# Four-layer graph network: a dense pass over chunks, plus edge-row passes

A Trainium2 kernel in raw Bass, and a series of changes to it. Each change is traced through the code, then its result is given.

`dense` handles the rows in chunks of C = 500, and its loop overlaps the back of chunk c with the front of chunk c + 1. The tensor engine transposes into `pF`, forms the skip product in `pG`, and runs 16 weight groups per chunk through the two-slot PSUM buffer `ring`, which the scalar engine evacuates with bias and activation. The vector engine adds biases and normalises through `ln_vector`, while Pool computes the reciprocal deviations in `ln_pool` and part of the front's elementwise work. The sync engine loads `xr` and stores `o`. Each engine follows its own program, and semaphores counted per chunk, per group or per normalisation round order the shared buffers; further functions treat the rows that edges touch.

## The inputs

The reference program's inputs, by name, type and shape:

~~~text
x: float32 [20000, 256]
src: int32 [5000]
dst: int32 [5000]
edge_attr_64: float32 [5000, 64]
L0_gnn_Wq: float32 [256, 256]
L0_gnn_bq: float32 [256]
L0_gnn_Wk: float32 [256, 256]
L0_gnn_bk: float32 [256]
L0_gnn_Wv: float32 [256, 256]
L0_gnn_bv: float32 [256]
L0_gnn_Wskip: float32 [256, 256]
L0_gnn_bskip: float32 [256]
L0_gnn_gamma: float32 [256]
L0_gnn_beta_ln: float32 [256]
L1_gnn_W: float32 [256, 256]
L1_gnn_W_e: float32 [64, 256]
L1_gnn_att_src: float32 [8, 32]
L1_gnn_att_dst: float32 [8, 32]
L1_gnn_att_edge: float32 [8, 32]
L1_gnn_bias: float32 [256]
L1_gnn_gamma: float32 [256]
L1_gnn_beta: float32 [256]
L2_gnn_W_in: float32 [256, 256]
L2_gnn_b_in: float32 [256]
L2_gnn_W_agg: float32 [3, 256, 256]
L2_gnn_W_self: float32 [3, 256, 256]
L2_gnn_b_hid: float32 [3, 256]
L2_gnn_W_out: float32 [256, 256]
L2_gnn_b_out: float32 [256]
L3_gnn_W1: float32 [256, 512]
L3_gnn_b1: float32 [512]
L3_gnn_W2: float32 [512, 512]
L3_gnn_b2: float32 [512]
L3_gnn_W3: float32 [512, 256]
L3_gnn_b3: float32 [256]
~~~

## The kernel

This version passes the check below. Parts that the changes do not touch are left out, as marked.

~~~python
from contextlib import ExitStack
import concourse.bass as bass
from concourse import mybir
F32 = mybir.dt.float32
I32 = mybir.dt.int32
U32 = mybir.dt.uint32
BF16 = mybir.dt.bfloat16
ALU = mybir.AluOpType
ACT = mybir.ActivationFunctionType
AX = mybir.AxisListType
P = 128
R = 125
J = 4
C = R * J
D = 256
DB = D // P
EPS = 1e-5
BIG = 1e30
def rows_of(table, n):
    return table[bass.ds(n * C, C), :].rearrange("(j p) d -> p j d", p=R)
def wide(row, j=J):
    return row.unsqueeze(1).broadcast_to([row.shape[0], j, row.shape[1]])
def wait(e, s, value):
    e.wait_ge(s, value)
    e.nop(nofuse=True)
def transposes(e, K, out, rows, blocks, width=P):
    for k in range(blocks):
        for j in range(J):
            last = e.transpose(out[0:width, k, j * R:(j + 1) * R],
                               rows[:, j, k * width:(k + 1) * width], K["ident"][0:R, 0:R])
    return last
def product_T(e, out, w, m, xT, blocks, first=True, last=True):
    for k in range(blocks):
        mm = e.matmul(out, w[:, k, m * P:(m + 1) * P], xT[:, k, :],
                      start=first and k == 0, stop=last and k == blocks - 1)
    return mm
def product_rows(e, out, w, xT, blocks, aggT=None, ident=None):
    for j in range(J):
        if aggT is None:
            for k in range(blocks):
                mm = e.matmul(out[0:R, j, :], xT[:, k, j * R:(j + 1) * R], w[:, k, :],
                              start=k == 0, stop=k == blocks - 1)
        else:
            for m in range(DB):
                half = out[0:R, j, m * P:(m + 1) * P]
                for k in range(blocks):
                    e.matmul(half, xT[:, k, j * R:(j + 1) * R], w[:, k, m * P:(m + 1) * P],
                             start=k == 0, stop=False)
                mm = e.matmul(half, aggT[:, m, j * R:(j + 1) * R], ident[:, :], start=False, stop=True)
    return mm
def agg_rows(e, out, aggT, ident):
    for j in range(J):
        for k in range(DB):
            mm = e.transpose(out[0:R, j, k * P:(k + 1) * P], aggT[:, k, j * R:(j + 1) * R], ident[:, :])
    return mm
def ln_vector(e, K, L, t, src, dst):
    for j in range(J):
        ins = e.bn_stats(L["stats"][:, j, :], src[:, j, :])
    ins.then_inc(L["s_stats"], 1)
    wait(e, L["s_stats"], t)
    for j in range(J):
        ins = e.bn_aggr(L["mv"][:, j, :], L["stats"][:, j, :])
    ins.then_inc(L["s_var"], 1)
    e.wait_ge(L["s_rstd"], t)
    for j in range(J):
        ins = e.tensor_scalar(dst[:, j, :], src[:, j, :], L["mv"][:, j, 0:1], L["rstd"][:, j:j + 1],
                              ALU.subtract, ALU.mult)
    return ins
def ln_pool(e, K, L, t):
    wait(e, L["s_var"], t)
    e.tensor_scalar(L["vare"][:, :], L["mv"][:, :, 1], EPS, None, ALU.add).then_inc(L["s_vare"], 1)
    e.wait_ge(L["s_vare"], t)
    e.tensor_tensor(L["rstd"][:, :], L["vare"][:, :], K["mhalf"][:, :], ALU.pow).then_inc(L["s_rstd"], 1)
def ln_buffers(sb, sem, name):
    return dict(
        stats=sb(f"{name}_stats", [R, J, 6]), mv=sb(f"{name}_mv", [R, J, 2]),
        vare=sb(f"{name}_vare", [R, J]), rstd=sb(f"{name}_rstd", [R, J]),
        s_stats=sem(f"{name}_s_stats"), s_var=sem(f"{name}_s_var"),
        s_vare=sem(f"{name}_s_vare"), s_rstd=sem(f"{name}_s_rstd"))
def scopes(nc, ctx, name):
    def sb(n, s, d=F32):
        return ctx.enter_context(nc.sbuf_tensor(f"{name}_{n}", s, d))
    def ps(n, s, d=F32):
        return ctx.enter_context(nc.psum_tensor(f"{name}_{n}", s, d))
    sems = []
    def sem(n):
        sems.append(nc.alloc_semaphore(name=f"{name}_{n}"))
        return sems[-1]
    def done():
        if sems:
            nc.clear_and_free_semaphores(sems)
            nc.all_engine_barrier()
    ctx.callback(done)
    return sb, ps, sem
def load_constants(nc, K, A):
    mats = {"Wq": A["L0_gnn_Wq"], "Wk": A["L0_gnn_Wk"], "Wv": A["L0_gnn_Wv"], "Wskip": A["L0_gnn_Wskip"],
# ... lines 97 to 103 left out
    for l in range(3):
        cols[f"b_hid{l}"] = A["L2_gnn_b_hid"][l]
    rows = {"bskip": A["L0_gnn_bskip"], "gamma0": A["L0_gnn_gamma"], "beta0": A["L0_gnn_beta_ln"],
            "bias1": A["L1_gnn_bias"], "gamma1": A["L1_gnn_gamma"], "beta1": A["L1_gnn_beta"],
            "b_out": A["L2_gnn_b_out"], "b3": A["L3_gnn_b3"]}
# ... lines 109 to 117 left out
    with ExitStack() as ctx:
# ... lines 119 to 122 left out
        def _(e):
            for n, m in mats.items():
                e.dma_start(K[n][:, :, :], m.rearrange("(k p) n -> p k n", p=P)).then_inc(s_w, 16)
            for n, m in cols.items():
                e.dma_start(K[n][:, :], m.rearrange("(k p) -> p k", p=P),
                            allow_slow_non_contiguous=True).then_inc(s_w, 16)
            for n, m in rows.items():
                e.dma_start(K[n][:, :], m.unsqueeze(0).broadcast_to([R, m.shape[0]])).then_inc(s_w, 16)
            e.wait_ge(s_w, 16 * (len(mats) + len(cols) + len(rows)))
        @block.gpsimd
        def _(e):
            e.memset(K["mhalf"][:, :], -0.5)
            e.memset(K["ident"][:, :], 0.0).then_inc(s_i0, 1)
            e.wait_ge(s_i0, 1)
            e.affine_select(out=K["ident"][:, :], in_=K["ident"][:, :], compare_op=ALU.not_equal, fill=1.0,
                            base=0, pattern=[[-1, P]], channel_multiplier=1).then_inc(s_i1, 1)
def dense(nc, K, A, N):
    chunks = N // C
    RING = 2
    with ExitStack() as ctx:
        sb, ps, sem = scopes(nc, ctx, "dense")
        xr, xb, u = sb("xr", [R, J, D]), sb("xb", [R, J, D]), sb("u", [R, J, D])
        v = sb("v", [R, J, D])
        x1, x2, x3 = sb("x1", [R, J, D]), sb("x2", [R, J, D]), sb("x3", [R, J, D])
        t3, o, z = sb("t3", [R, J, D]), sb("o", [R, J, D]), sb("z", [R, J, D])
        xT, x2T, x3T = sb("xT", [P, DB, C]), sb("x2T", [P, DB, C]), sb("x3T", [P, DB, C])
        h = [sb(f"h{i}", [P, DB, C]) for i in range(2)]
        g1, g2 = sb("g1", [P, 2 * DB, C]), sb("g2", [P, 2 * DB, C])
        pF = ps("pF", [P, DB, 512])
        pG = ps("pG", [P, J, D])
        pO = ps("pO", [P, J, D])
        ring = ps("ring", [P, RING, 512])
        LF, LB = ln_buffers(sb, sem, "front"), ln_buffers(sb, sem, "back")
        s_x, s_xT, s_xTc, s_skip = sem("s_x"), sem("s_xT"), sem("s_xTc"), sem("s_skip")
        s_u, s_g, s_n0, s_xb0, s_ga0, s_t0 = (sem("s_u"), sem("s_g"), sem("s_n0"), sem("s_xb0"),
                                              sem("s_ga0"), sem("s_t0"))
        s_x1, s_y, s_xb1, s_n1, s_ga1, s_t1 = (sem("s_x1"), sem("s_y"), sem("s_xb1"), sem("s_n1"),
                                               sem("s_ga1"), sem("s_t1"))
        s_x2, s_x2T, s_x2Tc = sem("s_x2"), sem("s_x2T"), sem("s_x2Tc")
        s_mm, s_ev = sem("s_mm"), sem("s_ev")
        s_o, s_oa, s_ob, s_x3, s_x3T, s_x3Tc = (sem("s_o"), sem("s_oa"), sem("s_ob"), sem("s_x3"),
                                                sem("s_x3T"), sem("s_x3Tc"))
        s_z, s_za, s_zr, s_zb, s_out, s_st = (sem("s_z"), sem("s_za"), sem("s_zr"), sem("s_zb"),
                                              sem("s_out"), sem("s_st"))
        s_out0 = sem("s_out0")
        groups = [(K["W_in"], x2T, DB, m, K["b_in"], h[0], False) for m in range(DB)]
        for l in range(3):
            groups += [(K[f"Wself{l}"], h[l % 2], DB, m, K[f"b_hid{l}"], h[(l + 1) % 2], True)
                       for m in range(DB)]
        hL = h[1]
        G2 = len(groups)
        groups += [(K["W1"], x3T, DB, m, K["b1"], g1, True) for m in range(2 * DB)]
        groups += [(K["W2"], g1, 2 * DB, m, K["b2"], g2, True) for m in range(2 * DB)]
        G = len(groups)
        block = ctx.enter_context(nc.Block())
        @block.sync
        def _(e):
            e.dma_start(xr[:], rows_of(A["x"], 0)).then_inc(s_x, 16)
            with e.Fori(0, chunks - 1) as c:
                wait(e, s_t0, c + 1)
                e.dma_start(xr[:], rows_of(A["x"], c + 1)).then_inc(s_x, 16)
                wait(e, s_out, c + 1)
                e.dma_start(rows_of(A["out"], c), o[:]).then_inc(s_st, 16)
            e.wait_ge(s_out, chunks)
            e.dma_start(rows_of(A["out"], chunks - 1), o[:]).then_inc(s_st, 16)
            e.wait_ge(s_st, 16 * chunks + 1)
        def pe_front_x(e, c):
            wait(e, s_x, 16 * c + 16)
            transposes(e, K, pF, xr, DB).then_inc(s_xT, 1)
        def pe_front_skip(e, c):
            wait(e, s_xTc, c + 1)
            product_rows(e, pG, K["Wskip"], xT, DB).then_inc(s_skip, 1)
        def pe_front_x2(e, c):
            wait(e, s_x2, c + 1)
            transposes(e, K, pF, x2, DB).then_inc(s_x2T, 1)
        def pe_group(e, c, g):
            w, xin, nb, m, _, _, _ = groups[g]
            first_of_layer = g == 0 or groups[g - 1][1] is not xin
            wait(e, s_ev, c * G + (RING + g if first_of_layer else g + 1))
            product_T(e, ring[:, g % RING, 0:C], w, m, xin, nb).then_inc(s_mm, 1)
        def pe_back_1(e, c):
            wait(e, s_x2Tc, c + 1)
            for g in range(G2):
                pe_group(e, c, g)
            wait(e, s_ev, c * G + G2 + RING)
            product_rows(e, pO, K["W_out"], hL, DB).then_inc(s_o, 1)
        def pe_back_2(e, c):
            wait(e, s_x3, c + 1)
            transposes(e, K, pF, x3, DB).then_inc(s_x3T, 1)
            wait(e, s_x3Tc, c + 1)
            for g in range(G2, G):
                pe_group(e, c, g)
            wait(e, s_ev, c * G + G + RING)
            product_rows(e, pO, K["W3"], g2, 2 * DB).then_inc(s_z, 1)
        @block.tensor
        def _(e):
            pe_front_x(e, 0)
            pe_front_skip(e, 0)
            pe_front_x2(e, 0)
            with e.Fori(0, chunks - 1) as c:
                pe_back_1(e, c)
                pe_front_x(e, c + 1)
                pe_front_skip(e, c + 1)
                pe_back_2(e, c)
                pe_front_x2(e, c + 1)
            pe_back_1(e, chunks - 1)
            pe_back_2(e, chunks - 1)
        def act_evac(e, c, g):
            _, _, _, m, bias, out, relu = groups[g]
            e.wait_ge(s_mm, c * G + g + 1)
            e.activation(out[:, m, :], ring[:, g % RING, 0:C], ACT.Relu if relu else ACT.Identity,
                         bias=bias[:, m:m + 1]).then_inc(s_ev, 1)
        def act_front_x(e, c):
            e.wait_ge(s_xT, c + 1)
            e.activation(xT[:, :, :], pF[:, :, 0:C], ACT.Copy).then_inc(s_xTc, 1)
        def act_gelu(e, c):
            e.wait_ge(s_u, c + 1)
            e.activation(v[:, :, :], u[:, :, :], ACT.Gelu).then_inc(s_g, 1)
        def act_front_x2(e, c):
            e.wait_ge(s_x2T, c + 1)
            e.activation(x2T[:, :, :], pF[:, :, 0:C], ACT.Copy).then_inc(s_x2Tc, 1)
        @block.scalar
        def _(e):
            e.sem_inc(s_ev, RING)
            act_front_x(e, 0)
            act_gelu(e, 0)
            act_front_x2(e, 0)
            def act_back_1(c):
                for g in range(G2):
                    act_evac(e, c, g)
            def act_back_2(c):
                e.wait_ge(s_x3T, c + 1)
                e.activation(x3T[:, :, :], pF[:, :, 0:C], ACT.Copy).then_inc(s_x3Tc, 1)
                for g in range(G2, G):
                    act_evac(e, c, g)
            def act_final(c):
                e.wait_ge(s_za, c + 1)
                e.activation(z[:, :, :], z[:, :, :], ACT.Relu).then_inc(s_zr, 1)
            with e.Fori(0, chunks - 1) as c:
                act_back_1(c)
                act_front_x(e, c + 1)
                act_gelu(e, c + 1)
                act_back_2(c)
                act_final(c)
                act_front_x2(e, c + 1)
            act_back_1(chunks - 1)
            act_back_2(chunks - 1)
            act_final(chunks - 1)
        def dve_front_u(e, c):
            e.drain()
            e.wait_ge(s_skip, c + 1)
            e.tensor_tensor(u[:, :, :], pG[0:R, :, :], wide(K["bskip"][:, :]), ALU.add).then_inc(s_u, 1)
        def dve_front(e, c):
            e.drain()
            e.wait_ge(s_g, c + 1)
            ln_vector(e, K, LF, 4 * c + 1, v, u).then_inc(s_n0, 1)
            e.wait_ge(s_t0, c + 1)
            ln_vector(e, K, LF, 4 * c + 2, u, x1).then_inc(s_x1, 1)
            e.wait_ge(s_y, c + 1)
            ln_vector(e, K, LF, 4 * c + 3, u, v).then_inc(s_n1, 1)
            e.wait_ge(s_t1, c + 1)
            ln_vector(e, K, LF, 4 * c + 4, v, x2).then_inc(s_x2, 1)
        def dve_back_1(e, c):
            e.drain()
            e.wait_ge(s_o, c + 1)
            e.tensor_tensor(t3[:, :, :], pO[0:R, :, :], wide(K["b_out"][:, :]), ALU.add).then_inc(s_oa, 1)
            e.wait_ge(s_oa, c + 1)
            e.tensor_tensor(t3[:, :, :], t3[:, :, :], x2[:, :, :], ALU.add).then_inc(s_ob, 1)
            e.wait_ge(s_ob, c + 1)
            ln_vector(e, K, LB, 2 * c + 1, t3, x3).then_inc(s_x3, 1)
        def dve_back_2(e, c):
            e.drain()
            e.wait_ge(s_z, c + 1)
            e.tensor_tensor(z[:, :, :], pO[0:R, :, :], wide(K["b3"][:, :]), ALU.add).then_inc(s_za, 1)
            e.wait_ge(s_zr, c + 1)
            e.tensor_tensor(t3[:, :, :], z[:, :, :], x3[:, :, :], ALU.add).then_inc(s_zb, 1)
            e.wait_ge(s_zb, c + 1)
            ln_vector(e, K, LB, 2 * c + 2, t3, z).then_inc(s_out0, 1)
        @block.vector
        def _(e):
            dve_front_u(e, 0)
            dve_front(e, 0)
            with e.Fori(0, chunks - 1) as c:
                dve_back_1(e, c)
                dve_front_u(e, c + 1)
                dve_front(e, c + 1)
                dve_back_2(e, c)
            dve_back_1(e, chunks - 1)
            dve_back_2(e, chunks - 1)
        @block.gpsimd
        def _(e):
            e.sem_inc(s_st, 1)
            def pool_front(c):
                e.drain()
                e.wait_ge(s_x, 16 * c + 16)
                e.tensor_tensor(xb[:, :, :], xr[:, :, :], wide(K["beta0"][:, :]), ALU.add).then_inc(s_xb0, 1)
                ln_pool(e, K, LF, 4 * c + 1)
                e.wait_ge(s_n0, c + 1)
                e.tensor_tensor(u[:, :, :], u[:, :, :], wide(K["gamma0"][:, :]), ALU.mult).then_inc(s_ga0, 1)
                e.wait_ge(s_ga0, c + 1)
                e.wait_ge(s_xb0, c + 1)
                e.tensor_tensor(u[:, :, :], u[:, :, :], xb[:, :, :], ALU.add).then_inc(s_t0, 1)
                ln_pool(e, K, LF, 4 * c + 2)
                e.wait_ge(s_x1, c + 1)
                e.tensor_tensor(u[:, :, :], x1[:, :, :], wide(K["bias1"][:, :]), ALU.add).then_inc(s_y, 1)
                e.tensor_tensor(xb[:, :, :], x1[:, :, :], wide(K["beta1"][:, :]), ALU.add).then_inc(s_xb1, 1)
                ln_pool(e, K, LF, 4 * c + 3)
                e.wait_ge(s_n1, c + 1)
                e.tensor_tensor(v[:, :, :], v[:, :, :], wide(K["gamma1"][:, :]), ALU.mult).then_inc(s_ga1, 1)
                e.wait_ge(s_ga1, c + 1)
                e.wait_ge(s_xb1, c + 1)
                e.tensor_tensor(v[:, :, :], v[:, :, :], xb[:, :, :], ALU.add).then_inc(s_t1, 1)
                ln_pool(e, K, LF, 4 * c + 4)
            def pool_out(c):
                e.wait_ge(s_out0, c + 1)
                wait(e, s_st, 16 * c + 1)
                e.tensor_copy(o[:, :, :], z[:, :, :]).then_inc(s_out, 1)
            pool_front(0)
            with e.Fori(0, chunks - 1) as c:
                ln_pool(e, K, LB, 2 * c + 1)
                pool_front(c + 1)
                ln_pool(e, K, LB, 2 * c + 2)
                pool_out(c)
            ln_pool(e, K, LB, 2 * (chunks - 1) + 1)
            ln_pool(e, K, LB, 2 * (chunks - 1) + 2)
            pool_out(chunks - 1)
TILES = 40
U = 8
FAR = 1 << 17
def column_loop(e, K, body):
    with e.Fori(0, TILES // U) as i:
        body(i)
def rank_edges(nc, K, A, name, key, table):
    E = key.shape[0]
    with ExitStack() as ctx:
        sb, ps, sem = scopes(nc, ctx, name)
        keyI, keyF = sb("keyI", [R, E], I32), sb("keyF", [R, E])
        count, before = sb("count", [R, 2 * E]), sb("before", [R, 2 * E], BF16)
        less = sb("less", [R, E], BF16)
        srcC, dstC, keyC = sb("srcC", [R, TILES], I32), sb("dstC", [R, TILES], I32), sb("keyC", [R, TILES])
        rank, rankU = sb("rank", [R, TILES]), sb("rankU", [R, TILES], U32)
        pay = sb("pay", [R, TILES, 4], I32)
        idx8, pay8 = sb("idx8", [R, U], U32), sb("pay8", [R, U, 4], I32)
        s_ld, s_count, s_pos, s_rank, s_c8, s_sc = (sem("s_ld"), sem("s_count"), sem("s_pos"),
                                                    sem("s_rank"), sem("s_c8"), sem("s_sc"))
        block = ctx.enter_context(nc.Block())
        @block.sync
        def _(e):
            e.dma_start(keyI[:], key.unsqueeze(0).broadcast_to([R, E])).then_inc(s_ld, 16)
            for c, a in ((srcC, A["src"]), (dstC, A["dst"])):
                e.dma_start(c[:], a.rearrange("(t p) -> p t", p=R), allow_slow_non_contiguous=True)\
                    .then_inc(s_ld, 16)
        @block.vector
        def _(e):
            e.wait_ge(s_ld, 48)
            e.tensor_copy(keyF[:], keyI[:])
            e.tensor_copy(keyC[:], (srcC if key is A["src"] else dstC)[:])
            e.wait_ge(s_pos, 1)
            e.tensor_copy(pay[:, :, 0], srcC[:])
            e.tensor_copy(pay[:, :, 1], dstC[:])
            e.wait_ge(s_count, 1)
            e.tensor_scalar(before[:], count[:], float(E), 0.5, ALU.is_lt, ALU.mult)
            e.drain()
            with e.Fori(0, TILES) as t:
# ... lines 387 to 392 left out
        def _(e):
# ... lines 394 to 396 left out
            e.iota(count[:], pattern=[[1, 2 * E]], base=0, channel_multiplier=-1,
                   allow_small_or_imprecise_dtypes=True).then_inc(s_count, 1)
            e.wait_ge(s_rank, 1)
            def body(i):
# ... lines 401 to 419 left out
        def _(e):
            for i in range(2):
                e.dma_start(rows[i][:], S["edges"][i].rearrange("(t p) w -> p t w", p=R)).then_inc(s_ld, 16)
            e.wait_ge(s_z, 1)
            e.dma_start(S["nodes"].rearrange("(p a) w -> p (a w)", p=R), zero[:]).then_inc(s_st, 16)
            e.wait_ge(s_Tc, 1)
            for i in range(2):
                e.dma_start(S["key"][i], keyT[i][:]).then_inc(s_st, 16)
            e.wait_ge(s_st, 48)
        @block.vector
        def _(e):
            e.memset(zero[:], 0.0).then_inc(s_z, 1)
            e.wait_ge(s_ld, 32)
            for i in range(2):
                e.tensor_copy(K["srcF"][i][:], rows[i][:, :, 0])
                e.tensor_copy(K["dstF"][i][:], rows[i][:, :, 1])
                e.tensor_copy(K["srcU"][i][:], rows[i][:, :, 0])
                last = e.tensor_copy(K["dstU"][i][:], rows[i][:, :, 1])
            last = e.tensor_copy(K["ordU"][:], rows[0][:, :, 2])
            last.then_inc(s_col, 1)
            e.wait_ge(s_T, 1)
            for i in range(2):
                last = e.tensor_copy(keyT[i][:], pk[0:TILES, i, 0:R])
            last.then_inc(s_Tc, 1)
        @block.tensor
        def _(e):
            e.wait_ge(s_col, 1)
            e.transpose(pk[0:TILES, 0, 0:R], K["dstF"][0][:], K["ident"][0:R, 0:R])
            e.transpose(pk[0:TILES, 1, 0:R], K["srcF"][1][:], K["ident"][0:R, 0:R]).then_inc(s_T, 1)
def load_segments(nc, K, name, S, i, seg):
    E = K["E"]
# ... lines 451 to 456 left out
        def _(e):
            e.dma_start(keyB[:], S["key"][i].rearrange("t p -> (t p)").unsqueeze(0).broadcast_to([P, E]))\
                .then_inc(s_ld, 16)
        @block.vector
        def _(e):
            e.memset(seg[:, 0:1], 0.0)
            e.memset(seg[:, E:E + 1], 0.0)
            e.wait_ge(s_ld, 16)
            e.tensor_tensor(seg[:, 1:E], keyB[:, 1:E], keyB[:, 0:E - 1], ALU.is_equal)
def node_maps(nc, K, A, S):
    E, N = K["E"], K["N"]
    with ExitStack() as ctx:
# ... lines 469 to 493 left out
        def _(e):
# ... lines 495 to 497 left out
            for i in range(2):
                if i:
                    e.wait_ge(s_c, 1)
                e.tensor_tensor_scan(cnt[:], seg[i][:, 0:E], one[:, 0:1].broadcast_to([P, E]), 0.0,
                                     ALU.mult, ALU.add).then_inc(s_cnt, 1)
            e.wait_ge(s_c, 2)
            e.wait_ge(s_pos, 1)
# ... lines 505 to 569 left out
        def _(e):
            e.wait_ge(s_one, 1)
            for i in range(2):
                e.wait_ge(s_cnt, i + 1)
                for t in range(TILES):
                    e.matmul(pc[0:R, 2 * i, t:t + 1], cnt[0:1, t * R:(t + 1) * R], one[0:1, 0:1],
                             start=True, stop=True)
                    mm = e.matmul(pc[0:R, 2 * i + 1, t:t + 1], seg[i][0:1, t * R + 1:(t + 1) * R + 1],
                                  one[0:1, 0:1], start=True, stop=True)
                mm.then_inc(s_c, 1)
        @block.gpsimd
        def _(e):
            e.iota(pos[:], pattern=[[R, TILES]], base=0, channel_multiplier=1,
                   allow_small_or_imprecise_dtypes=True).then_inc(s_pos, 1)
            e.wait_ge(s_at, 1)
            for i in range(2):
                def body(j):
# ... lines 587 to 590 left out
                    for k in range(U):
                        e.indirect_dma_start(S["nodes"], bass.IndirectOffsetOnAxis(ap=idx8[:, k:k + 1], axis=0),
                                             pay8[:, k, :], None, bounds_check=2 * N - 1,
                                             oob_is_err=False).then_inc(s_sc, 16)
                    wait(e, s_sc, turn * (16 * U) + 16 * U)
                column_loop(e, K, body)
# ... lines 597 to 624 left out
        def _(e):
            e.dma_start(We[:], A["L1_gnn_W_e"]).then_inc(s_ld, 16)
            for n in att:
                e.dma_start(att[n][:], drams[n].rearrange("h c -> (h c)").unsqueeze(0).broadcast_to([P, D]))\
                    .then_inc(s_ld, 16)
        @block.vector
        def _(e):
            e.wait_ge(s_ld, 64)
            for n, out in (("src", K["WAs"]), ("dst", K["WAd"])):
                e.drain()
                e.tensor_tensor(prod[:], K["W"][:, :, :], att[n][:].unsqueeze(1).broadcast_to([P, DB, D]), ALU.mult)
                e.drain()
                e.tensor_reduce(out[:], prod[:].rearrange("p k (h c) -> p k h c", h=8), AX.X, ALU.add)
            e.drain()
            e.tensor_tensor(prod[0:64, 0, :], We[:], att["edge"][0:64, :], ALU.mult)
            e.drain()
            e.tensor_reduce(K["WAe"][:], prod[0:64, 0, :].rearrange("p (h c) -> p h c", h=8), AX.X, ALU.add)
        @block.gpsimd
        def _(e):
            def keep(t, base, pattern, cm):
                e.drain()
                e.affine_select(out=t, in_=t, compare_op=ALU.is_ge, fill=0.0, base=base, pattern=pattern,
                                channel_multiplier=cm)
            for t, w in ((K["rep0"], 64), (K["rep1"], 32)):
                e.memset(t[:], 1.0)
                keep(t[:], 0, [[1, D]], -w)
                keep(t[:], w - 1, [[-1, D]], w)
            e.memset(K["sum0"][:], 1.0)
            keep(K["sum0"][:], 0, [[P, DB], [-64, 4]], 1)
            keep(K["sum0"][:], 63, [[-P, DB], [64, 4]], -1)
def gather(e, table, idx, idxb, buf, n, s_idx, t, s_row):
    e.tensor_copy(idxb[:], idx[:, bass.ds(n * J, J)]).then_inc(s_idx, 1)
    wait(e, s_idx, t)
    for j in range(J):
        e.indirect_dma_start(buf[:, j, :], None, table, bass.IndirectOffsetOnAxis(ap=idxb[:, j:j + 1], axis=0))\
            .then_inc(s_row, 16)
def edge_scan(e, seg, n, src, agg, carry, blocks):
    for k in range(blocks):
        e.tensor_tensor_scan(agg[:, k, :], seg[:, bass.ds(n * C, C)], src[:, k, 0:C], carry[:, k:k + 1],
# ... lines 664 to 682 left out
        def _(e):
            with e.Fori(0, n_chunks) as n:
                e.sem_inc(s_go, 1)
                wait(e, s_alc, n + 1)
                wait(e, s_vc, n + 1)
                e.dma_start(S["V"][bass.ds(n, 1)].rearrange("o p k c -> p (o k) c"), vT[:]).then_inc(s_st, 16)
                wait(e, s_st, n * 16 + 16)
        @block.gpsimd
        def _(e):
            with e.Fori(0, n_chunks) as n:
                wait(e, s_go, n + 1)
                gather(e, A["x"], K["srcU"][0], idxb[0], ms, n, s_idx, 2 * n + 1, s_row)
                gather(e, A["x"], K["dstU"][0], idxb[1], ow, n, s_idx, 2 * n + 2, s_row)
# ... lines 696 to 716 left out
        def _(e):
            with e.Fori(0, n_chunks) as n:
                e.wait_ge(s_T, n + 1)
                e.activation(msT[:], p[0][:, :, 0:C], ACT.Copy)
                e.activation(owT[:], p[1][:, :, 0:C], ACT.Copy).then_inc(s_Tc, 1)
                e.wait_ge(s_qk, n + 1)
                for m in range(DB):
                    a = e.activation(qT[:, m, :], p[2][:, m, 0:C], ACT.Identity, bias=K["bq"][:, m:m + 1])
                a.then_inc(s_q, 1)
                e.wait_ge(s_v, n + 1)
                for m in range(DB):
                    a = e.activation(vT[:, m, :], p[0][:, m, 0:C], ACT.Identity, bias=K["bv"][:, m:m + 1])
                a.then_inc(s_vc, 1)
        @block.vector
        def _(e):
            with e.Fori(0, n_chunks) as n:
                e.wait_ge(s_q, n + 1)
                for m in range(DB):
                    v = e.scalar_tensor_tensor(out=prod[:, m, :], in0=p[3][:, m, 0:C], scalar=K["bk"][:, m:m + 1],
                                               in1=qT[:, m, :], op0=ALU.add, op1=ALU.mult)
                v.then_inc(s_pr, 1)
                e.wait_ge(s_al, n + 1)
                e.tensor_scalar(alpha[0:4, bass.ds(n * C, C)], p[1][0:4, 0, 0:C], 0.125, None, ALU.mult)\
                    .then_inc(s_alc, 1)
# ... lines 741 to 754 left out
        def _(e):
            with e.Fori(0, n_chunks) as n:
                e.sem_inc(s_go, 1)
                e.dma_start(ow[:], rows_of(S["X1"], n)).then_inc(s_lin, 16)
                wait(e, s_alc, n + 1)
                wait(e, s_vc, n + 1)
                e.dma_start(S["V"][bass.ds(n, 1)].rearrange("o p k c -> p (o k) c"), vT[:]).then_inc(s_st, 16)
                wait(e, s_st, n * 16 + 16)
        @block.gpsimd
        def _(e):
            with e.Fori(0, n_chunks) as n:
                wait(e, s_go, n + 1)
                gather(e, S["X1"], K["m1s"], idxb[0], ms, n, s_idx, 2 * n + 1, s_row)
                gather(e, A["edge_attr_64"], K["ordU"], idxb[1], ea, n, s_idx, 2 * n + 2, s_row)
# ... lines 769 to 787 left out
        def _(e):
            with e.Fori(0, n_chunks) as n:
                e.wait_ge(s_T, n + 1)
                e.activation(msT[:], p[0][:, :, 0:C], ACT.Copy)
                e.activation(eaT[:], p[2][0:64, 0, 0:C], ACT.Copy)
                e.activation(owT[:], p[1][:, :, 0:C], ACT.Copy).then_inc(s_Tc, 1)
                e.wait_ge(s_v, n + 1)
                e.activation(vT[:], p[0][:, :, 0:C], ACT.Copy).then_inc(s_vc, 1)
        @block.vector
        def _(e):
            with e.Fori(0, n_chunks) as n:
                e.wait_ge(s_al, n + 1)
                e.tensor_copy(alpha[0:8, bass.ds(n * C, C)], p[3][0:8, 0, 0:C])
                e.tensor_copy(adst[0:8, bass.ds(n * C, C)], p[3][0:8, 1, 0:C]).then_inc(s_alc, 1)
def softmax(nc, K, name, H, seg, alpha, adst):
    E = K["E"]
    with ExitStack() as ctx:
# ... lines 805 to 809 left out
        def last_of_segment(e):
            e.tensor_tensor_scan(mm[:, ::-1], fr[:, E:0:-1], mm[:, ::-1], 0.0 - BIG, ALU.add, ALU.max)
        @block.vector
        def _(e):
# ... lines 814 to 829 left out
            e.drain()
            e.tensor_tensor(al, al, mm, ALU.subtract).then_inc(s_sub, 1)
            e.wait_ge(s_exp, 1)
            e.tensor_tensor_scan(mm, sg[:, 0:E], al, 0.0, ALU.mult, ALU.add)
# ... lines 834 to 842 left out
        def _(e):
            e.wait_ge(s_sub, 1)
            e.activation(al, al, ACT.Exp).then_inc(s_exp, 1)
def layer0_rows(nc, K, A, S, seg, attn):
    with ExitStack() as ctx:
# ... lines 848 to 853 left out
        L = ln_buffers(sb, sem, "l0")
# ... lines 855 to 861 left out
        def _(e):
            for base, msg in parts:
                with e.Fori(base, base + half) as n:
                    e.sem_inc(s_go, 1)
                    if msg:
                        e.dma_start(vT[:], S["V"][bass.ds(n, 1)].rearrange("o p k c -> p (o k) c")).then_inc(s_lin, 16)
                    wait(e, s_x1, n + 1)
                    e.dma_start(rows_of(S["X1"], n), x1[:]).then_inc(s_st, 16)
                    wait(e, s_st, n * 16 + 16)
        @block.gpsimd
        def _(e):
            for base, msg in parts:
                with e.Fori(base, base + half) as n:
                    wait(e, s_go, n + 1)
                    gather(e, A["x"], K["dstU"][0] if msg else K["srcU"][1], idxb, ow, n - base, s_idx, n + 1, s_row)
                    wait(e, s_row, n * (16 * J) + 16 * J)
                    e.tensor_tensor(xb[:], ow[:], wide(K["beta0"][:, :]), ALU.add).then_inc(s_xb, 1)
                    ln_pool(e, K, L, 2 * n + 1)
                    e.wait_ge(s_n, n + 1)
                    e.tensor_tensor(u[:], u[:], wide(K["gamma0"][:, :]), ALU.mult).then_inc(s_ga, 1)
                    e.wait_ge(s_xb, n + 1)
                    e.wait_ge(s_ga, n + 1)
                    e.tensor_tensor(u[:], u[:], xb[:], ALU.add).then_inc(s_t, 1)
                    ln_pool(e, K, L, 2 * n + 2)
        @block.tensor
# ... lines 887 to 902 left out
        def _(e):
            with e.Fori(0, 2 * half) as n:
                e.wait_ge(s_T, n + 1)
                e.activation(owT[:], pT[:, :, 0:C], ACT.Copy).then_inc(s_Tc, 1)
                e.wait_ge(s_u, n + 1)
                e.activation(v[:], u[:], ACT.Gelu).then_inc(s_g, 1)
        @block.vector
        def _(e):
            e.memset(carry[:], 0.0)
            e.drain()
            for base, msg in parts:
                with e.Fori(base, base + half) as n:
# ... lines 915 to 920 left out
                    e.wait_ge(s_r, n + 1)
                    e.tensor_tensor(u[:], pR[0:R, :, :], wide(K["bskip"][:, :]), ALU.add).then_inc(s_u, 1)
                    e.wait_ge(s_g, n + 1)
                    ln_vector(e, K, L, 2 * n + 1, v, u).then_inc(s_n, 1)
                    e.wait_ge(s_t, n + 1)
                    ln_vector(e, K, L, 2 * n + 2, u, x1).then_inc(s_x1, 1)
                    e.drain()
def layer1_rows(nc, K, A, S, seg, attn):
    with ExitStack() as ctx:
# ... lines 930 to 935 left out
        L = ln_buffers(sb, sem, "l1")
# ... lines 937 to 944 left out
        def _(e):
            e.dma_start(b_in[:], A["L2_gnn_b_in"].unsqueeze(0).broadcast_to([R, D])).then_inc(s_b, 16)
            for base, msg in parts:
                with e.Fori(base, base + half) as n:
                    e.dma_start(x1[:], rows_of(S["X1"], n)).then_inc(s_lin, 16)
                    if msg:
                        e.dma_start(vT[:], S["V"][bass.ds(n, 1)].rearrange("o p k c -> p (o k) c")).then_inc(s_v, 16)
                    wait(e, s_x2, n + 1)
                    e.dma_start(rows_of(S["X2"], n), x2[:]).then_inc(s_st, 16)
                    wait(e, s_hc, n + 1)
                    e.dma_start(rows_of(S["H"][0], n), h[:]).then_inc(s_st, 16)
                    wait(e, s_st, n * 32 + 32)
        @block.gpsimd
        def _(e):
            for base, msg in parts:
                with e.Fori(base, base + half) as n:
                    wait(e, s_lin, n * 16 + 16)
                    e.tensor_tensor(u[:], x1[:], wide(K["bias1"][:, :]), ALU.add).then_inc(s_y, 1)
                    e.tensor_tensor(xb[:], x1[:], wide(K["beta1"][:, :]), ALU.add).then_inc(s_xb, 1)
                    ln_pool(e, K, L, 2 * n + 1)
                    e.wait_ge(s_n, n + 1)
                    e.tensor_tensor(v[:], v[:], wide(K["gamma1"][:, :]), ALU.mult).then_inc(s_ga, 1)
                    e.wait_ge(s_xb, n + 1)
                    e.wait_ge(s_ga, n + 1)
                    e.tensor_tensor(v[:], v[:], xb[:], ALU.add).then_inc(s_t, 1)
                    ln_pool(e, K, L, 2 * n + 2)
        @block.tensor
        def _(e):
            for base, msg in parts:
                with e.Fori(base, base + half) as n:
                    if msg:
# ... lines 976 to 981 left out
                        agg_rows(e, pR, agg, K["ident"]).then_inc(s_r, 1)
                    e.wait_ge(s_x2, n + 1)
                    transposes(e, K, pT, x2, DB).then_inc(s_T, 1)
                    e.wait_ge(s_Tc, n + 1)
                    product_rows(e, pR, K["W_in"], x2T, DB).then_inc(s_h, 1)
        @block.scalar
        def _(e):
            with e.Fori(0, 2 * half) as n:
                e.wait_ge(s_T, n + 1)
                e.activation(x2T[:], pT[:, :, 0:C], ACT.Copy).then_inc(s_Tc, 1)
        @block.vector
        def _(e):
# ... lines 994 to 996 left out
            for base, msg in parts:
                with e.Fori(base, base + half) as n:
                    if msg:
# ... lines 1000 to 1004 left out
                        wait(e, s_r, n + 1)
                        e.wait_ge(s_y, n + 1)
                        e.tensor_tensor(u[:], u[:], pR[0:R, :, :], ALU.add)
                        e.drain()
                    else:
                        wait(e, s_y, n + 1)
                    ln_vector(e, K, L, 2 * n + 1, u, v).then_inc(s_n, 1)
                    e.wait_ge(s_t, n + 1)
                    ln_vector(e, K, L, 2 * n + 2, v, x2).then_inc(s_x2, 1)
                    e.wait_ge(s_h, n + 1)
                    e.tensor_tensor(h[:], pR[0:R, :, :], wide(b_in[:, :]), ALU.add).then_inc(s_hc, 1)
                    e.drain()
def layer2_rows(nc, K, A, S, seg, l):
    tail = l == 2
    with ExitStack() as ctx:
# ... lines 1020 to 1027 left out
        L = ln_buffers(sb, sem, "l2")
# ... lines 1029 to 1037 left out
        def _(e):
            e.dma_start(bias[:], A["L2_gnn_b_hid"][l].unsqueeze(0).broadcast_to([R, D])).then_inc(s_b, 16)
            for base, msg in parts:
                with e.Fori(base, base + half) as n:
# ... lines 1042 to 1044 left out
                    if tail and not msg:
                        e.dma_start(x2[:], rows_of(S["X2"], n)).then_inc(s_x2, 16)
                    if tail:
                        wait(e, s_x3, n + 1)
# ... lines 1049 to 1097 left out
        def _(e):
            with e.Fori(0, 2 * half) as n:
                e.wait_ge(s_T, n + 1)
                e.activation(owT[:], pT[:, :, 0:C], ACT.Copy).then_inc(s_Tc, 1)
                e.wait_ge(s_b1, n + 1)
                e.activation(h[:], u[:], ACT.Relu).then_inc(s_h, 1)
                if tail:
                    e.wait_ge(s_hT, n + 1)
                    e.activation(hT[:], pT[:, :, 0:C], ACT.Copy).then_inc(s_hTc, 1)
        @block.vector
        def _(e):
# ... lines 1109 to 1111 left out
            for base, msg in parts:
                with e.Fori(base, base + half) as n:
# ... lines 1114 to 1119 left out
                    wait(e, s_r, n + 1)
                    e.tensor_tensor(u[:], pR[0:R, :, :], wide(bias[:, :]), ALU.add).then_inc(s_b1, 1)
                    if tail:
                        wait(e, s_o, n + 1)
# ... lines 1124 to 1127 left out
                        e.drain()
                        ln_vector(e, K, L, n + 1, u, x3).then_inc(s_x3, 1)
                    e.drain()
def layer3_rows(nc, K, A, S, seg, l):
    with ExitStack() as ctx:
# ... lines 1133 to 1148 left out
        L = ln_buffers(sb, sem, "l3")
# ... lines 1150 to 1157 left out
        G = 16 * J
# ... lines 1159 to 1171 left out
        def _(e):
            e.dma_start(bias[:], vec.unsqueeze(0).broadcast_to([R, vec.shape[0]])).then_inc(s_b, 16)
            for base, msg in parts:
                with e.Fori(base, base + half) as n:
                    e.sem_inc(s_go, 1)
                    if not (msg and l == 0):
                        e.dma_start(ow[:], rows_of(src, n)).then_inc(s_own, 16)
                    if l == 2 and not msg:
                        e.dma_start(x3[:], rows_of(S["X3"], n)).then_inc(s_x3, 16)
                    if l == 0:
                        wait(e, s_g, n + 1)
                        e.dma_start(rows_of(S["G"], n), g[:]).then_inc(s_st, 16)
                        wait(e, s_st, n * 16 + 16)
# ... lines 1185 to 1191 left out
        def _(e):
            for base, msg in parts:
                with e.Fori(base, base + half) as n:
# ... lines 1195 to 1200 left out
                    if l == 2:
# ... lines 1202 to 1209 left out
                        ln_pool(e, K, L, n + 1)
                        wait(e, s_out, n + 1)
                        for j in range(J):
                            e.indirect_dma_start(A["out"], bass.IndirectOffsetOnAxis(ap=idxb[2][:, j:j + 1], axis=0),
# ... lines 1214 to 1216 left out
        def _(e):
            for base, msg in parts:
                with e.Fori(base, base + half) as n:
# ... lines 1220 to 1239 left out
                    if l == 1:
                        e.wait_ge(s_g, n + 1)
                        transposes(e, K, pM, g, 2 * DB).then_inc(s_gT, 1)
                        e.wait_ge(s_gTc, n + 1)
                        product_rows(e, pRows, K["W3"], gT, 2 * DB).then_inc(s_z, 1)
        @block.scalar
        def _(e):
            with e.Fori(0, 2 * half) as n:
                e.wait_ge(s_b1, n + 1)
                e.activation(g[:], u[:], ACT.Relu).then_inc(s_g, 1)
                if l == 1:
                    e.wait_ge(s_gT, n + 1)
                    e.activation(gT[:, 0:2, :], pM[:, 0:2, 0:C], ACT.Copy)
                    e.activation(gT[:, 2:4, :], pM[:, 2:4, 0:C], ACT.Copy).then_inc(s_gTc, 1)
        @block.vector
        def _(e):
# ... lines 1256 to 1258 left out
            for base, msg in parts:
                with e.Fori(base, base + half) as n:
# ... lines 1261 to 1279 left out
                    else:
# ... lines 1281 to 1284 left out
                        else:
                            own_there(e, n, msg)
                        e.tensor_tensor(u[:], ow[:], wide(bias[:, :]), ALU.add).then_inc(s_b1, 1)
                        wait(e, s_g, n + 1)
                        x3_there(e, n, msg)
                        e.tensor_tensor(u[:], g[:], x3[:], ALU.add)
                        e.drain()
                        ln_vector(e, K, L, n + 1, u, z).then_inc(s_out, 1)
                    e.drain()
def build(nc, A):
    K = {}
    N, _ = A["x"].shape
    E = A["src"].shape[0]
    K["N"], K["E"] = N, E
    def scratch(name, shape, d=F32):
        return nc.dram_tensor(name, shape, d, kind="Internal").ap()
    S = dict(
# ... lines 1302 to 1304 left out
        V=scratch("V", [E // C, P, DB, C]),
        X1=scratch("X1", [2 * E, D]), X2=scratch("X2", [2 * E, D]), X3=scratch("X3", [2 * E, D]),
        H=[scratch(f"H{i}", [2 * E, D]) for i in range(3)],
        G=scratch("G", [2 * E, 2 * D]), Z=scratch("Z", [2 * E, D]))
# ... lines 1309 to 1349 left out
_INS = ['x', 'src', 'dst', 'edge_attr_64', 'L0_gnn_Wq', 'L0_gnn_bq', 'L0_gnn_Wk', 'L0_gnn_bk', 'L0_gnn_Wv',
# ... lines 1351 to 1355 left out
def kernel(**inputs):
# ... lines 1357 to 1362 left out
    for name in _INS:
        a = _np.ascontiguousarray(inputs[name])
        arrays[f"in_{name}_dram"] = a
        args[name] = nc.dram_tensor(f"in_{name}_dram", a.shape, _mybir.dt.from_np(a.dtype), kind="ExternalInput").ap()
    out_shape = inputs['x'].shape
    args["out"] = nc.dram_tensor("out_0_dram", out_shape, _mybir.dt.float32, kind="ExternalOutput").ap()
# ... lines 1369 to 1372 left out
~~~

## The check

Each version is built for the chip and then run in the instruction-level simulator with its race detector on. The run must end, and the outputs must be finite and agree with the reference within bounds. A version can fail by a data race (a PSUM bank conflict among them), a semaphore race, a deadlock, NaN or inf, wrong values, a read of memory that it has not written, or a refusal by the build. The simulator fills memory that was never written with NaN and refuses most reads of bytes that still belong to an earlier tile.

## Change 1, to the kernel above

~~~diff
--- before.py
+++ after.py
@@ -53,7 +53,7 @@
         for k in range(DB):
             mm = e.transpose(out[0:R, j, k * P:(k + 1) * P], aggT[:, k, j * R:(j + 1) * R], ident[:, :])
     return mm
-def ln_vector(e, K, L, t, src, dst):
+def ln_stats(e, L, t, src):
     for j in range(J):
         ins = e.bn_stats(L["stats"][:, j, :], src[:, j, :])
     ins.then_inc(L["s_stats"], 1)
@@ -61,11 +61,26 @@
     for j in range(J):
         ins = e.bn_aggr(L["mv"][:, j, :], L["stats"][:, j, :])
     ins.then_inc(L["s_var"], 1)
+def ln_scale(e, L, t, src, dst):
     e.wait_ge(L["s_rstd"], t)
     for j in range(J):
         ins = e.tensor_scalar(dst[:, j, :], src[:, j, :], L["mv"][:, j, 0:1], L["rstd"][:, j:j + 1],
                               ALU.subtract, ALU.mult)
     return ins
+def ln_affine(e, L, t, src, gamma, plus, dst):
+    wait(e, L["s_var"], t)
+    for j in range(J):
+        e.scalar_tensor_tensor(out=dst[:, j, :], in0=src[:, j, :], scalar=L["mv"][:, j, 0:1], in1=gamma[:, :],
+                               op0=ALU.subtract, op1=ALU.mult)
+    e.drain()
+    e.wait_ge(L["s_rstd"], t)
+    for j in range(J):
+        ins = e.scalar_tensor_tensor(out=dst[:, j, :], in0=dst[:, j, :], scalar=L["rstd"][:, j:j + 1],
+                                     in1=plus[:, j, :], op0=ALU.mult, op1=ALU.add)
+    return ins
+def ln_vector(e, K, L, t, src, dst):
+    ln_stats(e, L, t, src)
+    return ln_scale(e, L, t, src, dst)
 def ln_pool(e, K, L, t):
     wait(e, L["s_var"], t)
     e.tensor_scalar(L["vare"][:, :], L["mv"][:, :, 1], EPS, None, ALU.add).then_inc(L["s_vare"], 1)
@@ -220,9 +235,10 @@
             pe_front_skip(e, 0)
             pe_front_x2(e, 0)
             with e.Fori(0, chunks - 1) as c:
-                pe_back_1(e, c)
+                e.wait_ge(s_x2Tc, c + 1)
                 pe_front_x(e, c + 1)
                 pe_front_skip(e, c + 1)
+                pe_back_1(e, c)
                 pe_back_2(e, c)
                 pe_front_x2(e, c + 1)
             pe_back_1(e, chunks - 1)
@@ -259,9 +275,9 @@
                 e.wait_ge(s_za, c + 1)
                 e.activation(z[:, :, :], z[:, :, :], ACT.Relu).then_inc(s_zr, 1)
             with e.Fori(0, chunks - 1) as c:
-                act_back_1(c)
                 act_front_x(e, c + 1)
                 act_gelu(e, c + 1)
+                act_back_1(c)
                 act_back_2(c)
                 act_final(c)
                 act_front_x2(e, c + 1)
@@ -272,16 +288,22 @@
             e.drain()
             e.wait_ge(s_skip, c + 1)
             e.tensor_tensor(u[:, :, :], pG[0:R, :, :], wide(K["bskip"][:, :]), ALU.add).then_inc(s_u, 1)
-        def dve_front(e, c):
-            e.drain()
+        def dve_front_1(e, c):
             e.wait_ge(s_g, c + 1)
-            ln_vector(e, K, LF, 4 * c + 1, v, u).then_inc(s_n0, 1)
+            ln_stats(e, LF, 4 * c + 1, v)
+            wait(e, s_xb0, c + 1)
+            ln_affine(e, LF, 4 * c + 1, v, K["gamma0"], xb, u).then_inc(s_t0, 1)
             e.wait_ge(s_t0, c + 1)
             ln_vector(e, K, LF, 4 * c + 2, u, x1).then_inc(s_x1, 1)
+        def dve_front_2(e, c):
+            e.wait_ge(s_x1, c + 1)
+            e.tensor_tensor(v[:, :, :], x1[:, :, :], wide(K["bias1"][:, :]), ALU.add).then_inc(s_y, 1)
             e.wait_ge(s_y, c + 1)
-            ln_vector(e, K, LF, 4 * c + 3, u, v).then_inc(s_n1, 1)
+            ln_stats(e, LF, 4 * c + 3, v)
+            wait(e, s_xb1, c + 1)
+            ln_affine(e, LF, 4 * c + 3, v, K["gamma1"], xb, u).then_inc(s_t1, 1)
             e.wait_ge(s_t1, c + 1)
-            ln_vector(e, K, LF, 4 * c + 4, v, x2).then_inc(s_x2, 1)
+            ln_vector(e, K, LF, 4 * c + 4, u, x2).then_inc(s_x2, 1)
         def dve_back_1(e, c):
             e.drain()
             e.wait_ge(s_o, c + 1)
@@ -301,46 +323,40 @@
         @block.vector
         def _(e):
             dve_front_u(e, 0)
-            dve_front(e, 0)
+            dve_front_1(e, 0)
+            dve_front_2(e, 0)
             with e.Fori(0, chunks - 1) as c:
+                dve_front_u(e, c + 1)
+                dve_front_1(e, c + 1)
                 dve_back_1(e, c)
-                dve_front_u(e, c + 1)
-                dve_front(e, c + 1)
+                dve_front_2(e, c + 1)
                 dve_back_2(e, c)
             dve_back_1(e, chunks - 1)
             dve_back_2(e, chunks - 1)
         @block.gpsimd
         def _(e):
             e.sem_inc(s_st, 1)
-            def pool_front(c):
+            def pool_front_1(c):
                 e.drain()
                 e.wait_ge(s_x, 16 * c + 16)
                 e.tensor_tensor(xb[:, :, :], xr[:, :, :], wide(K["beta0"][:, :]), ALU.add).then_inc(s_xb0, 1)
                 ln_pool(e, K, LF, 4 * c + 1)
-                e.wait_ge(s_n0, c + 1)
-                e.tensor_tensor(u[:, :, :], u[:, :, :], wide(K["gamma0"][:, :]), ALU.mult).then_inc(s_ga0, 1)
-                e.wait_ge(s_ga0, c + 1)
-                e.wait_ge(s_xb0, c + 1)
-                e.tensor_tensor(u[:, :, :], u[:, :, :], xb[:, :, :], ALU.add).then_inc(s_t0, 1)
                 ln_pool(e, K, LF, 4 * c + 2)
+            def pool_front_2(c):
                 e.wait_ge(s_x1, c + 1)
-                e.tensor_tensor(u[:, :, :], x1[:, :, :], wide(K["bias1"][:, :]), ALU.add).then_inc(s_y, 1)
                 e.tensor_tensor(xb[:, :, :], x1[:, :, :], wide(K["beta1"][:, :]), ALU.add).then_inc(s_xb1, 1)
                 ln_pool(e, K, LF, 4 * c + 3)
-                e.wait_ge(s_n1, c + 1)
-                e.tensor_tensor(v[:, :, :], v[:, :, :], wide(K["gamma1"][:, :]), ALU.mult).then_inc(s_ga1, 1)
-                e.wait_ge(s_ga1, c + 1)
-                e.wait_ge(s_xb1, c + 1)
-                e.tensor_tensor(v[:, :, :], v[:, :, :], xb[:, :, :], ALU.add).then_inc(s_t1, 1)
                 ln_pool(e, K, LF, 4 * c + 4)
             def pool_out(c):
                 e.wait_ge(s_out0, c + 1)
                 wait(e, s_st, 16 * c + 1)
                 e.tensor_copy(o[:, :, :], z[:, :, :]).then_inc(s_out, 1)
-            pool_front(0)
+            pool_front_1(0)
+            pool_front_2(0)
             with e.Fori(0, chunks - 1) as c:
+                pool_front_1(c + 1)
                 ln_pool(e, K, LB, 2 * c + 1)
-                pool_front(c + 1)
+                pool_front_2(c + 1)
                 ln_pool(e, K, LB, 2 * c + 2)
                 pool_out(c)
             ln_pool(e, K, LB, 2 * (chunks - 1) + 1)
~~~

The front's scale-and-shift work moves from Pool to the vector engine through `ln_affine`, and the front is split in two and interleaved anew with the back on four engines. Two things are to be checked: whether the new orders let every wait be met without a cycle, and whether `ln_affine` has finished reading `xb` before Pool rewrites it.

In trip c, `act_front_x` for chunk c + 1 leads the scalar loop, and `pe_front_x`, which raises its `s_xT`, precedes `pe_back_1`. `pe_front_skip` then gets `s_xTc`, `dve_front_u` at the head of the vector loop gets `s_skip`, and `act_gelu` gets `s_u`. `dve_front_1` takes `s_g` from it, and `s_xb0` and two rounds of `s_rstd` from `pool_front_1`, first on Pool. The back then runs on `s_mm`, `s_ev` and `s_o`; `dve_front_2` meets `pool_front_2` before both reach the last back normalisation. Every wait's producer is reachable, so no circle forms.

The second pass of `ln_affine` reads `xb`, and its last instruction raises `s_t0` or `s_t1`; the Trainium skill's PSUM page states that VectorE's queue is strict FIFO. The vector engine awaits `s_t0` before making `x1`, and `pool_front_2` rewrites `xb` only after `s_x1`. It awaits `s_t1` before statistics round 4c + 4, and Pool needs that round's `s_var` in `ln_pool` before reaching `pool_front_1(c + 1)`. Both rewrites follow the reads.

Verdict: it passes the check.

Result: the version passed the check.

## Change 2, to the kernel above

~~~diff
--- before.py
+++ after.py
@@ -247,9 +247,11 @@
             act_front_x(e, 0)
             act_gelu(e, 0)
             act_front_x2(e, 0)
-            def act_back_1(c):
+            def act_back_1(c, gelu=False):
                 for g in range(G2):
                     act_evac(e, c, g)
+                    if gelu and g == G2 // 2:
+                        act_gelu(e, c + 1)
             def act_back_2(c):
                 e.wait_ge(s_x3T, c + 1)
                 e.activation(x3T[:, :, :], pF[:, :, 0:C], ACT.Copy).then_inc(s_x3Tc, 1)
@@ -259,9 +261,8 @@
                 e.wait_ge(s_za, c + 1)
                 e.activation(z[:, :, :], z[:, :, :], ACT.Relu).then_inc(s_zr, 1)
             with e.Fori(0, chunks - 1) as c:
-                act_back_1(c)
                 act_front_x(e, c + 1)
-                act_gelu(e, c + 1)
+                act_back_1(c, gelu=True)
                 act_back_2(c)
                 act_final(c)
                 act_front_x2(e, c + 1)
~~~

On the scalar engine, `act_front_x` for the next chunk moves ahead of `act_back_1`, and `act_gelu` moves inside it after group `G2 // 2`; the other engines are unchanged. Two things are to be checked: whether `s_xT` can reach `act_front_x`'s value before `act_back_1` starts, and whether `s_u` can reach `act_gelu`'s value before the remaining groups are evacuated.

The prologue leaves `s_xT` at 1. In trip c = 0 the scalar engine begins with `act_front_x(e, c + 1)`, which waits for `s_xT` at 2. The second increment comes from `pe_front_x` for chunk 1, and the unchanged tensor loop issues `pe_back_1(e, c)` ahead of it. In `pe_back_1`, groups 0 and 1 pass on `s_ev` at 2, the value set by `e.sem_inc(s_ev, RING)`. Group 2 reads `h[0]`, opens a layer and waits for `RING + g` = 4. The two missing increments are the evacuations of groups 0 and 1 in `act_back_1`, behind `act_front_x`. Tensor waits for scalar and scalar for tensor.

The second place holds a further circle. `G2 // 2` is 4, so `act_gelu` follows five evacuations, with `s_ev` at 7. Group 6 needs 8, and both `pe_front_skip` and the `s_o` that `dve_back_1` awaits ahead of `dve_front_u` lie beyond group 6, so `s_u` could not reach 2. The scalar engine never gets that far, because `act_front_x` comes first in its loop.

Verdict: it deadlocks.

Result: the version deadlocked.

~~~text
DeadlockException: Deadlock detected!
simulate(): machine quiescent with 12 timeline(s) still parked — deadlock:
  Core 0: PE waits for ACT, ACT waits for PE.
  The program has branches, so an instruction said to be still to come may never run.
  Core 0: PE is stuck at I-1303 (EventSemaphore, just before kernel.py:34): dense_s_ev (Sem128) is 2 and must be >= 4. ACT I-1599 (Activation, kernel.py:233) would add 1, but comes 2 instructions after I-1593, where ACT is stuck; 31 more instructions would add to it.
  Core 0: ACT is stuck at I-1593 (Activation, kernel.py:237): dense_s_xT (Sem109) is 1 and must be >= 2. PE I-1355 (Matmult, kernel.py:29) would add 1, but comes 39 instructions after I-1303, where PE is stuck.
  Core 0: DVE is stuck at I-1787 (TensorTensor, kernel.py:289): dense_s_o (Sem129)
~~~

## Change 3, on top of change 1

~~~diff
--- before.py
+++ after.py
@@ -169,10 +169,8 @@
         ring = ps("ring", [P, RING, 512])
         LF, LB = ln_buffers(sb, sem, "front"), ln_buffers(sb, sem, "back")
         s_x, s_xT, s_xTc, s_skip = sem("s_x"), sem("s_xT"), sem("s_xTc"), sem("s_skip")
-        s_u, s_g, s_n0, s_xb0, s_ga0, s_t0 = (sem("s_u"), sem("s_g"), sem("s_n0"), sem("s_xb0"),
-                                              sem("s_ga0"), sem("s_t0"))
-        s_x1, s_y, s_xb1, s_n1, s_ga1, s_t1 = (sem("s_x1"), sem("s_y"), sem("s_xb1"), sem("s_n1"),
-                                               sem("s_ga1"), sem("s_t1"))
+        s_u, s_g, s_xb0, s_t0 = sem("s_u"), sem("s_g"), sem("s_xb0"), sem("s_t0")
+        s_x1, s_y, s_xb1, s_t1 = sem("s_x1"), sem("s_y"), sem("s_xb1"), sem("s_t1")
         s_x2, s_x2T, s_x2Tc = sem("s_x2"), sem("s_x2T"), sem("s_x2Tc")
         s_mm, s_ev = sem("s_mm"), sem("s_ev")
         s_o, s_oa, s_ob, s_x3, s_x3T, s_x3Tc = (sem("s_o"), sem("s_oa"), sem("s_ob"), sem("s_x3"),
@@ -235,10 +233,9 @@
             pe_front_skip(e, 0)
             pe_front_x2(e, 0)
             with e.Fori(0, chunks - 1) as c:
-                e.wait_ge(s_x2Tc, c + 1)
+                pe_back_1(e, c)
                 pe_front_x(e, c + 1)
                 pe_front_skip(e, c + 1)
-                pe_back_1(e, c)
                 pe_back_2(e, c)
                 pe_front_x2(e, c + 1)
             pe_back_1(e, chunks - 1)
@@ -275,9 +272,9 @@
                 e.wait_ge(s_za, c + 1)
                 e.activation(z[:, :, :], z[:, :, :], ACT.Relu).then_inc(s_zr, 1)
             with e.Fori(0, chunks - 1) as c:
+                act_back_1(c)
                 act_front_x(e, c + 1)
                 act_gelu(e, c + 1)
-                act_back_1(c)
                 act_back_2(c)
                 act_final(c)
                 act_front_x2(e, c + 1)
~~~

Four semaphores are removed, and `pe_back_1` and `act_back_1` return to the head of their loops, while the vector engine keeps `dve_front_u` and `dve_front_1` ahead of `dve_back_1`. Two things are to be checked: whether these differing orders let every wait be met without a cycle, and whether `pe_back_1`'s wait on `s_x2Tc` keeps `pe_front_x` from overwriting `pF` early.

`pe_back_1(e, c)` waits only for `s_x2Tc` at c + 1, due from the preceding trip or the prologue, and for `s_ev`; `act_back_1(c)` waits only for `s_mm`. The eight groups therefore pass between tensor and scalar alone, taking `s_ev` from 16c + 2 to 16c + 10, and the last product raises `s_o`. `pe_front_x` and `act_front_x` come next on their queues, so `s_xTc`, `s_skip`, `s_u` and `s_g` reach c + 2 in turn, `s_skip` serving `dve_front_u` and `s_g` serving `dve_front_1`, with `pool_front_1(c + 1)` at the head of Pool's loop. `dve_back_1` follows, needs `s_o` at c + 1, and raises the `s_x3` that `pe_back_2` awaits. No wait points back. The removed `s_n0`, `s_ga0`, `s_n1` and `s_ga1` have no use in the version it starts from.

`act_front_x2` raises `s_x2Tc` as its read of `pF` completes. `pe_back_1` opens with `wait(e, s_x2Tc, c + 1)`, and `pe_front_x(e, c + 1)` stands behind that wait on the same queue, so chunk c has left `pF` before chunk c + 1 is transposed into it.

Verdict: it passes the check.

Result: the version passed the check.

## Change 4, on top of change 3

~~~diff
--- before.py
+++ after.py
@@ -177,7 +177,6 @@
                                                 sem("s_x3T"), sem("s_x3Tc"))
         s_z, s_za, s_zr, s_zb, s_out, s_st = (sem("s_z"), sem("s_za"), sem("s_zr"), sem("s_zb"),
                                               sem("s_out"), sem("s_st"))
-        s_out0 = sem("s_out0")
         groups = [(K["W_in"], x2T, DB, m, K["b_in"], h[0], False) for m in range(DB)]
         for l in range(3):
             groups += [(K[f"Wself{l}"], h[l % 2], DB, m, K[f"b_hid{l}"], h[(l + 1) % 2], True)
@@ -233,9 +232,10 @@
             pe_front_skip(e, 0)
             pe_front_x2(e, 0)
             with e.Fori(0, chunks - 1) as c:
-                pe_back_1(e, c)
+                e.wait_ge(s_x2Tc, c + 1)
                 pe_front_x(e, c + 1)
                 pe_front_skip(e, c + 1)
+                pe_back_1(e, c)
                 pe_back_2(e, c)
                 pe_front_x2(e, c + 1)
             pe_back_1(e, chunks - 1)
@@ -260,9 +260,11 @@
             act_front_x(e, 0)
             act_gelu(e, 0)
             act_front_x2(e, 0)
-            def act_back_1(c):
+            def act_back_1(c, gelu=False):
                 for g in range(G2):
                     act_evac(e, c, g)
+                    if gelu and g == G2 // 2:
+                        act_gelu(e, c + 1)
             def act_back_2(c):
                 e.wait_ge(s_x3T, c + 1)
                 e.activation(x3T[:, :, :], pF[:, :, 0:C], ACT.Copy).then_inc(s_x3Tc, 1)
@@ -272,9 +274,8 @@
                 e.wait_ge(s_za, c + 1)
                 e.activation(z[:, :, :], z[:, :, :], ACT.Relu).then_inc(s_zr, 1)
             with e.Fori(0, chunks - 1) as c:
-                act_back_1(c)
                 act_front_x(e, c + 1)
-                act_gelu(e, c + 1)
+                act_back_1(c, gelu=True)
                 act_back_2(c)
                 act_final(c)
                 act_front_x2(e, c + 1)
@@ -316,7 +317,9 @@
             e.wait_ge(s_zr, c + 1)
             e.tensor_tensor(t3[:, :, :], z[:, :, :], x3[:, :, :], ALU.add).then_inc(s_zb, 1)
             e.wait_ge(s_zb, c + 1)
-            ln_vector(e, K, LB, 2 * c + 2, t3, z).then_inc(s_out0, 1)
+            ln_stats(e, LB, 2 * c + 2, t3)
+            wait(e, s_st, 16 * c + 1)
+            ln_scale(e, LB, 2 * c + 2, t3, o).then_inc(s_out, 1)
         @block.vector
         def _(e):
             dve_front_u(e, 0)
@@ -344,10 +347,6 @@
                 e.tensor_tensor(xb[:, :, :], x1[:, :, :], wide(K["beta1"][:, :]), ALU.add).then_inc(s_xb1, 1)
                 ln_pool(e, K, LF, 4 * c + 3)
                 ln_pool(e, K, LF, 4 * c + 4)
-            def pool_out(c):
-                e.wait_ge(s_out0, c + 1)
-                wait(e, s_st, 16 * c + 1)
-                e.tensor_copy(o[:, :, :], z[:, :, :]).then_inc(s_out, 1)
             pool_front_1(0)
             pool_front_2(0)
             with e.Fori(0, chunks - 1) as c:
@@ -355,10 +354,8 @@
                 ln_pool(e, K, LB, 2 * c + 1)
                 pool_front_2(c + 1)
                 ln_pool(e, K, LB, 2 * c + 2)
-                pool_out(c)
             ln_pool(e, K, LB, 2 * (chunks - 1) + 1)
             ln_pool(e, K, LB, 2 * (chunks - 1) + 2)
-            pool_out(chunks - 1)
 TILES = 40
 U = 8
 FAR = 1 << 17
~~~

The next chunk's front moves ahead of `pe_back_1`, `act_gelu` moves inside `act_back_1`, and the vector engine writes `o` directly in place of `pool_out`. Two things are to be checked: whether `act_gelu`'s wait on `s_u` can be met while later groups of `pe_back_1` await evacuation, and whether the wait on `s_st` keeps `ln_scale` from overwriting `o` before its previous store ends.

`pe_front_skip` for chunk c + 1 stands ahead of `pe_back_1`, `act_front_x` ahead of `act_back_1`, and `dve_front_u` leads the vector loop. So `s_xT`, `s_xTc`, `s_skip` and `s_u` reach c + 2 without any group of chunk c. `G2 // 2` is 4: at `act_gelu` groups 0 to 4 are evacuated and `s_ev` is 16c + 7. Group 5 needed 16c + 6, and group 6 opens a layer and waits for 16c + 8. The tensor engine may pause there, yet `s_u` needs nothing beyond it; `act_gelu` runs, group 5 is evacuated, and group 6 proceeds.

`s_st` starts at 1 from Pool's `e.sem_inc(s_st, 1)`, and each store of `o` adds 16. Before `ln_scale` writes chunk c, `wait(e, s_st, 16 * c + 1)` demands the full counts of stores 0 to c - 1. Store c is issued only after `s_out` reaches c + 1, raised by that `ln_scale`, so it cannot supply part of the count. Store c - 1 stands behind waits for `s_t0` and `s_out` at c, both already raised. `o` is free when rewritten.

Verdict: it passes the check.

Result: the version passed the check.
